# A change to a kernel

A Trainium2 kernel in raw Bass for eight cores. Each change is traced through the code before it is run; then its result is given, and at the end why.

## The inputs

The reference program's inputs, by name, type and shape, before any split over the cores:

~~~text
dense_ctx: float32 [512, 16]
ids: int32 [512, 64]
tbl_0: float32 [12500, 16]
tbl_1: float32 [1000, 16]
tbl_2: float32 [1000, 16]
tbl_3: float32 [125000, 16]
tbl_4: float32 [12500, 16]
tbl_5: float32 [1250, 16]
tbl_6: float32 [12500, 16]
tbl_7: float32 [125000, 16]
tbl_8: float32 [1000, 16]
tbl_9: float32 [1250, 16]
tbl_10: float32 [125000, 16]
tbl_11: float32 [12500, 16]
tbl_12: float32 [1250, 16]
tbl_13: float32 [125000, 16]
tbl_14: float32 [1250, 16]
tbl_15: float32 [1000, 16]
tbl_16: float32 [1250, 16]
tbl_17: float32 [1250, 16]
tbl_18: float32 [12500, 16]
tbl_19: float32 [1000, 16]
tbl_20: float32 [12500, 16]
tbl_21: float32 [12500, 16]
tbl_22: float32 [12500, 16]
tbl_23: float32 [125000, 16]
tbl_24: float32 [1250, 16]
tbl_25: float32 [12500, 16]
tbl_26: float32 [125000, 16]
tbl_27: float32 [1000, 16]
tbl_28: float32 [1250, 16]
tbl_29: float32 [1000, 16]
tbl_30: float32 [125000, 16]
tbl_31: float32 [1250, 16]
tbl_32: float32 [125000, 16]
tbl_33: float32 [12500, 16]
tbl_34: float32 [125000, 16]
tbl_35: float32 [1000, 16]
tbl_36: float32 [1250, 16]
tbl_37: float32 [1000, 16]
tbl_38: float32 [12500, 16]
tbl_39: float32 [12500, 16]
tbl_40: float32 [1250, 16]
tbl_41: float32 [125000, 16]
tbl_42: float32 [125000, 16]
tbl_43: float32 [12500, 16]
tbl_44: float32 [1250, 16]
tbl_45: float32 [1000, 16]
tbl_46: float32 [12500, 16]
tbl_47: float32 [125000, 16]
tbl_48: float32 [12500, 16]
tbl_49: float32 [1000, 16]
tbl_50: float32 [125000, 16]
tbl_51: float32 [12500, 16]
tbl_52: float32 [12500, 16]
tbl_53: float32 [1000, 16]
tbl_54: float32 [12500, 16]
tbl_55: float32 [1250, 16]
tbl_56: float32 [1000, 16]
tbl_57: float32 [1000, 16]
tbl_58: float32 [1000, 16]
tbl_59: float32 [1250, 16]
tbl_60: float32 [12500, 16]
tbl_61: float32 [1250, 16]
tbl_62: float32 [1250, 16]
tbl_63: float32 [1000, 16]
W_top1: float32 [400, 512]
b_top1: float32 [512]
W_top2: float32 [512, 256]
b_top2: float32 [256]
W_top3: float32 [256, 1]
L0_rec_W0: float32 [4096, 128]
L0_rec_W1: float32 [8192, 128]
L0_rec_W2: float32 [8192, 128]
~~~

## The kernel

This version passes the check below. Parts that the changes do not touch are left out, as marked.

~~~python
from contextlib import ExitStack
import numpy as np
import concourse.bass as bass
from concourse import mybir
ALU = mybir.AluOpType
ACT = mybir.ActivationFunctionType
AX = mybir.AxisListType
F32 = mybir.dt.float32
F32R = mybir.dt.float32r
I32 = mybir.dt.int32
CORES = 8
P = 128
B = 512
S = B // CORES
F = 64
D = 16
N = 128
TS = P // D
TILES = S // TS
H1, H2 = 512, 256
BLOCK = 32
GROUPS = [[0], [1], [2, 3], [4, 5], [6, 7]]
NG = len(GROUPS)
GROUP_OF = {t: g for g, tiles in enumerate(GROUPS) for t in tiles}
WIDE = max(len(tiles) for tiles in GROUPS) * P
WIDTH = [len(tiles) * P for tiles in GROUPS]
LOOKUPS = [len(tiles) * TS // 2 for tiles in GROUPS]
LOOKUP0 = [sum(LOOKUPS[:g]) for g in range(NG)]
TURN = 4
NT0 = BLOCK // 2 + 1
WARMUP = 9
TURN_LEAD = 2
TURNED = [1, 2, 3, 4, 8, 12, 16]
ZBUFS = 9
ZHBUFS = 4
SPLIT = [
# ... lines 37 to 42 left out
POOL_PRODUCTS = [[] for _ in GROUPS]
SPLITS = [(g, n) for g in range(NG) for n in SPLIT[g]]
SPLIT_INDEX = {gn: e for e, gn in enumerate(SPLITS)}
Z_INDEX = {}
for g in range(NG):
    for n in range(NT0):
        Z_INDEX[g, n] = sum((n in POOL_PRODUCTS[g]) == (m in POOL_PRODUCTS[h]) for h, m in Z_INDEX)
POOL_Z = [sum(len(POOL_PRODUCTS[h]) for h in range(g)) for g in range(NG + 1)]
DVE_Z = [g * NT0 - POOL_Z[g] for g in range(NG + 1)]
QUAD = 4
QUADS = F // QUAD
SLOTS = TILES * QUADS
YBANKS = 5
TMPS = 4
ROLES = [
    "DDFPPDPVPDPPDVPD",
    "FPDPPVPDPDPVPDPD",
    "FDPDPVPDPDPDPDPD",
    "FDPDPVPDPDPDPDPD",
    "FDPDPVPDPDPDPDPD",
    "FDPDPVPDPDPDPDPD",
    "FDPDPDPDPDPDPDDD",
    "FPDPDQQDQQQDDDDD",
]
ROLE = "".join(ROLES)
FIRST_D = [t * QUADS + ROLES[t].index("D") for t in range(TILES)]
ADD_LAG = 3
CHUNKS = 8
CH = F // CHUNKS
AHEAD = 3
WHOLE_QUADS = 11
EARLY = -1
HIGH_AT = [-1, 0, 1, 3, 4, 6, 8, 9]
LOW_AT = [1, 3, 13, 15, 17, 7, 9, 11]
HIGH_ORDER = sorted(range(CHUNKS), key=lambda c: HIGH_AT[c])
LOW_ORDER = sorted(range(CHUNKS), key=lambda c: LOW_AT[c])
HIGH0_AFTER = 1
BASE1_AT = 0
W0_SUM_AT = 8
def spread(g, head, tail):
    first, last = GROUPS[g - 1][0] * QUADS + head, (GROUPS[g - 1][-1] + 1) * QUADS - tail
    return [first + j * (last - first) // (STEPS - 1) for j in range(STEPS)]
LO_LAG, L0_LAG = 2, 5
STEPS = NT0 + L0_LAG
HEAD = [None, 5, 1, 5, 0]
TAIL = [None, 5, 5, 5, 5]
STEP_SLOT = [None] + [spread(g, HEAD[g], TAIL[g]) for g in range(1, NG)]
POOL_LEAD = 2
POOL_PRODUCTS_AT = {}
for g in range(1, NG):
    for n in POOL_PRODUCTS[g]:
        POOL_PRODUCTS_AT.setdefault(STEP_SLOT[g][n] - POOL_LEAD, []).append((g, n))
W0_HI_SLOT, W0_LO_SLOT = 22, 25
HALVES = 5
HALVES_SLOT = [None] + [GROUPS[g][0] * QUADS - HALVES for g in range(1, NG)]
XT_AT = [None, 4, 1, 5, 0]
XT_SLOT = [None] + [GROUPS[g - 1][0] * QUADS + XT_AT[g] for g in range(1, NG)]
FOLD_SLOTS = [5, 6, 7, 8]
H1_SLOT = 10
G_SLOT = [15] * (TILES - 1) + [13]
BD_SLOT = [12] * (TILES - 1) + [2]
SH = S // 2
LIN1_BEFORE = 2
LIN1_BANK = [3, 4, 0, 1]
H2_BANK = 2
NARROW = SLOTS - 2
L2_FROM = 122
L2_STEP = 13
L2_SECOND = F // 2
COLS = P // SH
LOOKUP_FROM = {3: 6, 4: 32}
LOOKUP_STEP = 2
LOOKUP_SLOT = {}
for g in LOOKUP_FROM:
    for k in range(LOOKUPS[g]):
        LOOKUP_SLOT.setdefault(LOOKUP_FROM[g] + LOOKUP_STEP * k, []).append((g, k))
EARLY_LOOKUPS = [(g, k) for g in range(NG) if g not in LOOKUP_FROM for k in range(LOOKUPS[g])]
def acc_ops():
    ops = [(k, 0, k) for k in range(SLOTS) if ROLE[k] == "D"]
    ops += [(v_slot(k), 1, k) for k in range(SLOTS) if ROLE[k] == "V"]
    return [k for _, _, k in sorted(ops)]
def v_slot(k):
    t = k // QUADS
    return min(k + (ADD_LAG if t < TILES - 1 else 1), (t + 1) * QUADS - 1)
ACC_INDEX = {k: e for e, k in enumerate(acc_ops())}
ACT_QUADS = [k for k in range(SLOTS) if ROLE[k] != "D"]
ACT_INDEX = {k: e for e, k in enumerate(ACT_QUADS)}
SECOND = [t * QUADS + ROLES[t].index("P") for t in range(TILES)]
POOL_QUADS = [k for k in range(SLOTS) if ROLE[k] == "P" and k not in SECOND]
CHAIN = {k: 1 if k // QUADS == TILES - 1 else sum(m // QUADS == k // QUADS and m < k for m in POOL_QUADS) % 2 for k in POOL_QUADS}
CHAIN_INDEX = {k: sum(m < k and CHAIN[m] == CHAIN[k] for m in POOL_QUADS) for k in POOL_QUADS}
SUM_QUADS = [k for k in range(SLOTS) if ROLE[k] == "Q"]
SUM_INDEX = {k: e for e, k in enumerate(SUM_QUADS)}
TMP_QUADS = [k for k in range(SLOTS) if ROLE[k] in "PVQ" and k not in SECOND]
TMP_INDEX = {k: e for e, k in enumerate(TMP_QUADS)}
CHUNKS_AT = {}
# ... lines 139 to 143 left out
TOP_SLOT, TOP_STEP = 98, 4
def accs_by(t):
    return sum(k < t * QUADS for k in ACC_INDEX)
def adds_by(t, chain):
    return sum(k < t * QUADS and CHAIN[k] == chain for k in POOL_QUADS)
def acts_by(t):
    return sum(k < t * QUADS for k in ACT_QUADS)
def tower(nc, tables, ids, mask, mask2, eye, eye2, eye4, w0a, w0b, w1, w2, dense, wt1, wt1d, bt1, wt2, bt2, wt3, y):
    with ExitStack() as ctx:
        def sb(name, shape, dt=F32):
            return ctx.enter_context(nc.sbuf_tensor(name, shape, dt))
        def psum(name, shape):
            return ctx.enter_context(nc.psum_tensor(name, shape, F32))
        def sem(name):
            return ctx.enter_context(nc.semaphore(name))
# ... lines 159 to 161 left out
        ident = sb("ident", [P, P])
# ... lines 163 to 167 left out
        xa = sb("xa", [P, 2, WIDE])
        xb = sb("xb", [P, 2, WIDE])
# ... lines 170 to 190 left out
        tmp = sb("tmp", [P, TMPS, QUAD * N])
# ... lines 192 to 202 left out
        yq = psum("yq", [P, YBANKS, QUAD * N])
        l0bank = psum("l0bank", [P, 512])
        gx = psum("gx", [P, 512])
        small = psum("small", [P, 512])
# ... lines 207 to 210 left out
        ones_ready = sem("ones_ready")
        looked_up = [sem(f"looked_up{g}") for g in range(NG)]
        ident_in = sem("ident_in")
        masks_in = sem("masks_in")
        w0_in = [sem("w0_in0"), sem("w0_in1"), sem("w0_in2")]
        w0_sum = [sem("w0_sum0"), sem("w0_sum1"), sem("w0_sum2")]
        w0_hi_ready = sem("w0_hi_ready")
        w0_lo_ready = sem("w0_lo_ready")
        w1_in = [sem(f"w1_in{c}") for c in range(CHUNKS)]
        w1_hi_ready = sem("w1_hi_ready")
        w1_lo_ready = sem("w1_lo_ready")
        w2_in = sem("w2_in")
        top_in = sem("top_in")
        base_act = sem("base_act")
        base1_act = sem("base1_act")
        base_dve = sem("base_dve")
        base_in = [None, None] + [sem(f"base_in{g}") for g in range(2, NG)]
        turned = sem("turned")
        z_ready = sem("z_ready")
        z_pool = sem("z_pool")
        z_used = sem("z_used")
        z_hi_ready = sem("z_hi_ready")
        z_lo_ready = sem("z_lo_ready")
        h0_whole_ready = sem("h0_whole_ready")
        h0_hi_ready = sem("h0_hi_ready")
        h0_lo_ready = sem("h0_lo_ready")
        h0_summed = sem("h0_summed")
        xt_ready = sem("xt_ready")
        xs_ready = sem("xs_ready")
# ... lines 240 to 265 left out
        stage = [w2_sb[:, c * CH:(c + 1) * CH, :] for c in range(CHUNKS)]
        w0b_sb = gbuf[:].rearrange("p i s -> p (i s)")[:, 0:(NT0 - 2) * N].rearrange("p (t n) -> p t n", n=N)
        w0_flat, z_flat = w0[:].rearrange("p t n -> p (t n)"), z[:].rearrange("p b c -> p (b c)")
        wt1_sb = w0_flat[:, 0:3 * H1].rearrange("p (k f) -> p k f", f=H1)
        wt1d_sb = w0_flat[0:D, 3 * H1:4 * H1]
        wt2_sb, wt3_sb, hid1, hid2, h2part = (
            z_flat[:, a:b].rearrange("p (k f) -> p k f", f=f) for a, b, f in
            ((0, 1024, H2), (1024, 1152, P), (1152, 1408, S), (1408, 1536, P), (1536, 1792, N)))
        wt3_sb, hid2 = wt3_sb[:, 0, :], hid2[:, 0, :]
        bt2_sb = z_flat[0:1, 1792:1792 + H2]
        W0_PARTS = [(1, 6), (6, 11), (11, NT0 - 1)]
        l0acc, xt = l0bank[:, 0:WIDE], l0bank[:, WIDE:]
        g_halves = [gx[:, 0:TS // 2 * F], small[:, 512 - TS // 2 * F:]]
        l2_out = [l0bank[:, 0:N], l0bank[:, N:2 * N]]
        lin1_out = [yq[:, bank, 0:S] for bank in LIN1_BANK]
        h2_out, lin2_out, y_out_bank = yq[:, H2_BANK, 0:S], small[:, 0:P], gx[0:1, 0:S]
        large_loads = [(wt1_sb[:, k, :], wt1[:, k, :]) for k in range(3)] + [(wt2_sb[:, k:k + 2, :], wt2[:, k:k + 2, :]) for k in (0, 2)]
        small_loads = [(wt1d_sb, wt1d), (bt1_sb[:], bt1), (bt2_sb, bt2),
                       (wt3_sb[0:S, :], wt3[0:1, :].to_broadcast([S, P])), (wt3_sb[S:P, :], wt3[1:2, :].to_broadcast([S, P])),
                       (dense_t[:], dense), (ident2[:], eye2), (ident4[:], eye4)]
        TOP_LOADED = 16 * (len(large_loads) + len(small_loads))
        block = ctx.enter_context(nc.Block())
        def raw_cols(g, rows):
            k = LOOKUP0[g]
            return raw[rows, k:k + LOOKUPS[g], :].rearrange("p k d -> p (k d)")
        def base_pieces(g):
            half, buf = WIDTH[g] // 2, g % 2
            pieces = []
            for h in range(2):
                cols, r0 = slice(h * half, (h + 1) * half), h * F
                pieces += [(xa[0:F, buf, cols], raw_cols(g, slice(r0, r0 + F))),
                           (xb[0:F, buf, cols], raw_cols(g, slice(r0, r0 + F))),
                           (xa[F:P, buf, cols], raw_cols(g, slice(r0, r0 + F))),
                           (xb[F:F + BLOCK, buf, cols], raw_cols(g, slice(r0 + BLOCK, r0 + F))),
                           (xb[F + BLOCK:P, buf, cols], raw_cols(g, slice(r0, r0 + BLOCK)))]
            return pieces
        def wait_product(engine, g, n):
            if n in POOL_PRODUCTS[g]:
                engine.wait_ge(z_pool, Z_INDEX[g, n] + 1)
            else:
                engine.wait_ge(z_ready, Z_INDEX[g, n] + 1)
        def make_product(engine, nc_engine, g, n, done):
            a, b = (0, TURN) if n == NT0 - 1 else (n // TURN, n % TURN)
            cols, zi = slice(0, WIDTH[g]), g * NT0 + n
            if n > 0 or g > 0:
                engine.wait_ge(turned, g * len(TURNED) + sum(m <= n for m in TURNED))
            if zi >= ZBUFS:
                engine.wait_ge(z_used, zi - ZBUFS + 1)
            in_a = xa_turned[:, a - 1, cols] if a else xa[:, g % 2, cols]
            in_b = xb_turned[:, b - 1, cols] if b else xb[:, g % 2, cols]
            nc_engine.tensor_tensor(z[:, zi % ZBUFS, cols], in_a, in_b, ALU.mult).then_inc(done, 1)
        def wait_base(engine, g):
            if g == 0:
                engine.wait_ge(base_act, 5)
                engine.wait_ge(base_dve, 5)
            elif g == 1:
                engine.wait_ge(base1_act, 10)
            else:
                engine.wait_ge(base_in[g], 16 * 10)
        def every_other_pair(ap, odd):
            return ap.rearrange("p (a b m) n -> p a b (m n)", b=2, m=2)[:, :, odd, :]
        def quads(sl):
            return sl.rearrange("p (m n) -> p m n", n=N)
        @block.sync
        def _(sp):
            sp.dma_start(ids_sb[:], ids).then_inc(ids_in, 16)
            for part, (a, b) in enumerate(W0_PARTS):
                if part == 2:
                    sp.wait_ge(lookups_issued, 1)
                first, last = (0 if part == 0 else a), (NT0 if b == NT0 - 1 else b)
                sp.dma_start(w0[:, first:last, :], w0a[:, first:last, :]).then_inc(w0_in[part], 16)
                sp.dma_start(w0b_sb[:, a - 1:b - 1, :], w0b[:, a - 1:b - 1, :]).then_inc(w0_in[part], 16)
                if part == 0:
                    sp.dma_start(ident[:], eye).then_inc(ident_in, 16)
            for c in range(CHUNKS):
                if c >= AHEAD:
                    sp.wait_ge(w1_in[c - AHEAD], 16)
                sp.dma_start(stage[c], w1[:, c * CH:(c + 1) * CH, :]).then_inc(w1_in[c], 16)
                if c == 0:
                    sp.dma_start(mask_sb[:], mask).then_inc(masks_in, 16)
                    sp.dma_start(half_mask[:], mask2).then_inc(masks_in, 16)
            def bring_base(g):
                sp.wait_ge(looked_up[g], 16 * LOOKUPS[g])
                sp.wait_ge(z_ready, DVE_Z[g - 1])
                if POOL_Z[g - 1] > 0:
                    sp.wait_ge(z_pool, POOL_Z[g - 1])
                sp.wait_ge(xt_ready, g - 1)
                for out, in_ in base_pieces(g):
                    sp.dma_start(out, in_).then_inc(base_in[g], 16)
            bring_base(2)
            sp.wait_ge(y_ready, WHOLE_QUADS)
            sp.wait_ge(w1_hi_ready, CHUNKS)
            sp.wait_ge(w1_lo_ready, len(LOW_ORDER))
            bring_base(3)
            for e in range(2 * CHUNKS):
                if e == W2_LATE:
                    bring_base(4)
                c = e // 2 * CH
                sp.wait_ge(y_ready, W2_SLOT + e * W2_STEP)
                sp.dma_start(every_other_pair(w2_sb[:, c:c + CH, :], e % 2), every_other_pair(w2[:, c:c + CH, :], e % 2)).then_inc(w2_in, 16)
            sp.wait_ge(z_used, NG * NT0)
            for out, in_ in small_loads:
                sp.dma_start(out, in_).then_inc(top_in, 16)
            for e, (out, in_) in enumerate(large_loads):
                sp.wait_ge(y_ready, TOP_SLOT + e * TOP_STEP)
                sp.dma_start(out, in_).then_inc(top_in, 16)
            sp.wait_ge(y_in_sbuf, 1)
            sp.dma_start(y, y_sb[:]).then_inc(y_out, 16)
            sp.wait_ge(y_out, 16)
        @block.gpsimd
        def _(pool):
            def lookup(g, k):
                col = LOOKUP0[g] + k
                nc.gpsimd.indirect_dma_start(out=raw[:, col, :], out_offset=None, in_=tables,
                                             in_offset=bass.IndirectOffsetOnAxis(ap=idx[:, col:col + 1], axis=0)
                                             ).then_inc(looked_up[g], 16)
            def block_diagonal(t):
                g = GROUP_OF[t]
                pool.wait_ge(xs_ready, g + 1)
                pool.wait_ge(xs_hi_ready, g + 1)
                if t == GROUPS[g][0]:
                    tiles = slice(t, t + len(GROUPS[g]))
                    nc.gpsimd.tensor_tensor(xs_lo[:, tiles, :], xs[:, tiles, :], xs_hi[:, tiles, :].bitcast(F32),
                                            ALU.subtract).then_inc(xs_lo_ready, 1)
                if t >= 2:
                    pool.wait_ge(g_ready, t - 1)
                pool.wait_ge(xs_lo_ready, g + 1)
                for out, in_ in ((bd_hi, xs_hi), (bd_lo, xs_lo)):
                    nc.gpsimd.tensor_tensor(out[:, t % 2], in_[:, t:t + 1, :].bitcast(F32).to_broadcast([P, TS // 2, F]),
                                            half_mask[:].unsqueeze(2).to_broadcast([P, TS // 2, F]), ALU.mult).then_inc(bd_ready, 1)
            def add(k):
                t = k // QUADS
                chain = CHAIN[k]
                pool.wait_ge(act_quad, ACT_INDEX[k] + 1)
                if CHAIN_INDEX[k] > 0:
                    pool.wait_ge(pool_add[chain], 16 * CHAIN_INDEX[k])
                nc.gpsimd.dma_start(acc_p[:, t % 2, chain, :], tmp[:, TMP_INDEX[k] % TMPS, :], accum_op=ALU.add
                                    ).then_inc(pool_add[chain], 16)
            def pool_sum_quad(k):
                acc = acc_p[:, (TILES - 1) % 2, 0, :]
                pool.wait_ge(act_quad, ACT_INDEX[k] + 1)
                if SUM_INDEX[k] > 0:
                    pool.wait_ge(pool_sum, SUM_INDEX[k])
                nc.gpsimd.tensor_tensor(acc, acc, tmp[:, TMP_INDEX[k] % TMPS, :], ALU.add).then_inc(pool_sum, 1)
            pool.wait_ge(ids_in, 16)
            nc.gpsimd.tensor_tensor(idx[:], ids_sb[:, 0:S // 2], ids_sb[:, S // 2:].to_broadcast([P, S // 2]), ALU.add).then_inc(idx_ready, 1)
            pool.wait_ge(idx_ready, 1)
            for n, (g, k) in enumerate(EARLY_LOOKUPS):
                if n == LOOKUPS[0]:
                    nc.gpsimd.memset(y_sb[:], 0.0).then_inc(lookups_issued, 1)
                lookup(g, k)
            pool.wait_ge(masks_in, 16 * 2)
            for s in range(SLOTS):
                if s % QUADS == BD_SLOT[s // QUADS]:
                    block_diagonal(s // QUADS)
                for g, n in POOL_PRODUCTS_AT.get(s, ()):
                    if n == POOL_PRODUCTS[g][0]:
                        wait_base(pool, g)
                    make_product(pool, nc.gpsimd, g, n, z_pool)
                for g, k in LOOKUP_SLOT.get(s, ()):
                    lookup(g, k)
                if s in CHAIN:
                    add(s)
                if s in SUM_INDEX:
                    pool_sum_quad(s)
            for g in range(NG):
                pool.wait_ge(looked_up[g], 16 * LOOKUPS[g])
        @block.scalar
        def _(act):
            def copy(out, in_, done):
                nc.scalar.activation(out, in_, ACT.Copy).then_inc(done, 1)
            def w1_high(c):
                act.wait_ge(w1_in[c], 16)
                copy(w1_hi[:, c * CH * N:(c + 1) * CH * N], stage[c].rearrange("p i n -> p (i n)"), w1_hi_ready)
            def high(g):
                act.wait_ge(z_used, (g + 1) * NT0)
                if g >= 2:
                    act.wait_ge(y_ready, (GROUPS[g - 2][-1] + 1) * QUADS)
                copy(h0_hi[:, g % 2, 0:WIDTH[g]], l0acc[:, 0:WIDTH[g]], h0_hi_ready)
            def x_out(g):
                act.wait_ge(xt_ready, g + 1)
                n = len(GROUPS[g])
                tiles, x = slice(GROUPS[g][0], GROUPS[g][0] + n), xt[:, 0:n * F].rearrange("p (t i) -> p t i", i=F)
                copy(xs[:, tiles, :], x, xs_ready)
                act.wait_ge(xs_ready, g + 1)
                copy(xs_hi[:, tiles, :], xs[:, tiles, :], xs_hi_ready)
            def z_high(g, n):
                i = SPLIT_INDEX[g, n]
                wait_product(act, g, n)
                if i >= ZHBUFS:
                    act.wait_ge(z_used, SPLITS[i - ZHBUFS][0] * NT0 + SPLITS[i - ZHBUFS][1] + 1)
                copy(z_hi[:, i % ZHBUFS, 0:WIDTH[g]], z[:, (g * NT0 + n) % ZBUFS, 0:WIDTH[g]], z_hi_ready)
            def scale(k):
                t, q = k // QUADS, k % QUADS
                if ROLE[k] == "F" or k == SECOND[t]:
                    act.wait_ge(xs_ready, GROUP_OF[t] + 1)
                    if t >= 2:
                        act.wait_ge(fold, 4 * (t - 2) + 2)
                    out = acc_p[:, t % 2, 0 if ROLE[k] == "F" else 1, :]
                else:
                    m = TMP_INDEX[k]
                    if m >= TMPS:
                        before = TMP_QUADS[m - TMPS]
                        if ROLE[before] == "P":
                            act.wait_ge(pool_add[CHAIN[before]], 16 * (CHAIN_INDEX[before] + 1))
                        elif ROLE[before] == "Q":
                            act.wait_ge(pool_sum, SUM_INDEX[before] + 1)
                        else:
                            act.wait_ge(acc_half, 2 * ACC_INDEX[before] + 2)
                    out = tmp[:, m % TMPS, :]
                act.wait_ge(y_ready, k + 1)
                for m in range(QUAD):
                    i = q * QUAD + m
                    ins = nc.scalar.activation(out[:, m * N:(m + 1) * N], yq[:, k % YBANKS, m * N:(m + 1) * N], ACT.Copy,
                                               scale=xs[:, t, i:i + 1])
                ins.then_inc(act_quad, 1)
            def g_out(t):
                act.wait_ge(g_ready, t + 1)
                for half in range(2):
                    s0 = t * TS + half * TS // 2
                    copy(gbuf[:, :, s0:s0 + TS // 2].rearrange("p i s -> p s i"), g_halves[half].rearrange("p (s i) -> p s i", i=F),
                         g_taken)
            def g_out_last(first, last):
                s0 = (TILES - 1) * TS
                copy(gbuf[:, first:last, s0:s0 + TS // 2].rearrange("p i s -> p s i"),
                     g_halves[0].rearrange("p (s i) -> p s i", i=F)[:, :, first:last], g_taken)
            def h1_high(t):
                act.wait_ge(fold, 4 * t + 4)
                if t >= 2:
                    act.wait_ge(g_ready, t - 1)
                copy(h1_hi[:, t % 2, :], h1[:, t % 2, :], h1_hi_ready)
            act.wait_ge(looked_up[0], 16 * LOOKUPS[0])
            for out, in_ in base_pieces(0)[1::2]:
                copy(out, in_, base_act)
            x_out(0)
            for e, c in enumerate(HIGH_ORDER):
                if e == HIGH0_AFTER:
                    act.wait_ge(z_used, NT0)
                    copy(h0_whole[:], l0acc[:, 0:P], h0_whole_ready)
                    high(0)
                if HIGH_AT[c] == EARLY:
                    w1_high(c)
            for s in range(SLOTS):
                t, q = s // QUADS, s % QUADS
                for c in HIGH_ORDER:
                    if HIGH_AT[c] == s:
                        w1_high(c)
                if s == BASE1_AT:
                    act.wait_ge(looked_up[1], 16 * LOOKUPS[1])
                    for out, in_ in base_pieces(1):
                        copy(out, in_, base1_act)
                if s == W0_HI_SLOT:
                    for part in range(len(W0_PARTS)):
                        act.wait_ge(w0_sum[part], 1)
                    copy(w0_hi[:], w0[:], w0_hi_ready)
                for g in range(1, NG):
                    if s == XT_SLOT[g] + 1:
                        x_out(g)
                if ROLE[s] != "D":
                    scale(s)
                if t >= 1 and q == H1_SLOT:
                    h1_high(t - 1)
                if t >= 2 and q == 0:
# ... lines 529 to 535 left out
                if s == (TILES - 1) * QUADS + G_SLOT[TILES - 1] + 1:
                    g_out(TILES - 2)
            act.wait_ge(l2_ready, 1)
            copy(h2part[:, 0, :], l2_out[0], h2part_ready)
            h1_high(TILES - 1)
            act.wait_ge(g_ready, TILES)
            g_out_last(0, L2_SECOND)
            g_out_last(L2_SECOND, F)
            act.wait_ge(g_taken_last, 2)
            copy(h1sum[:], small[:, 0:S], h2sum_ready)
            act.wait_ge(l2_ready, 2)
            copy(h2part[:, 1, :], l2_out[1], h2part_ready)
            act.wait_ge(top_in, TOP_LOADED)
            for m in range(0, H1 // P, 2):
                act.wait_ge(lin1, m + 1)
                nc.scalar.activation(hid1[:, m, :], lin1_out[m], ACT.Relu, bias=bt1_sb[:, m:m + 1]).then_inc(hid1_act, 1)
        @block.vector
        def _(dve):
            def w0_add(part):
                a, b = W0_PARTS[part]
                dve.wait_ge(w0_in[part], 32)
                nc.vector.tensor_tensor(w0[:, a:b, :], w0[:, a:b, :], w0b_sb[:, a - 1:b - 1, :], ALU.add).then_inc(w0_sum[part], 1)
            def w1_low(c):
                cols = slice(c * CH * N, (c + 1) * CH * N)
                dve.wait_ge(w1_hi_ready, HIGH_ORDER.index(c) + 1)
                nc.vector.tensor_tensor(w1_lo[:, cols], stage[c].rearrange("p i n -> p (i n)"), w1_hi[:, cols].bitcast(F32),
                                        ALU.subtract).then_inc(w1_lo_ready, 1)
            def turn(g, n):
                cols = slice(0, WIDTH[g])
                if n < TURN:
                    out, in_, by = xb_turned[:, n - 1, cols], xb[:, g % 2, cols], n
                elif n == NT0 - 1:
                    out, in_, by = xb_turned[:, TURN - 1, cols], xb[:, g % 2, cols], n
                else:
                    out, in_, by = xa_turned[:, n // TURN - 1, cols], xa[:, g % 2, cols], -n
                nc.vector.stream_shuffle(out, in_, [(u + by) % BLOCK for u in range(BLOCK)]).then_inc(turned, 1)
            def product(g, n):
                if n == 0:
                    wait_base(dve, g)
                    if g >= 1 and POOL_Z[g] > 0:
                        dve.wait_ge(z_pool, POOL_Z[g])
                    for first in range(1, TURN_LEAD):
                        turn(g, first)
                if n not in POOL_PRODUCTS[g]:
                    make_product(dve, nc.vector, g, n, z_ready)
                if n + TURN_LEAD in TURNED:
                    turn(g, n + TURN_LEAD)
            def z_low(g, n):
                i, cols = SPLIT_INDEX[g, n], slice(0, WIDTH[g])
                dve.wait_ge(z_hi_ready, i + 1)
                nc.vector.tensor_tensor(z_lo[:, i % ZHBUFS, cols], z[:, (g * NT0 + n) % ZBUFS, cols],
                                        z_hi[:, i % ZHBUFS, cols].bitcast(F32), ALU.subtract).then_inc(z_lo_ready, 1)
            def low(g):
                cols = slice(0, WIDTH[g])
                dve.wait_ge(h0_hi_ready, g + 1)
                nc.vector.tensor_tensor(h0_lo[:, g % 2, cols], l0acc[:, cols], h0_hi[:, g % 2, cols].bitcast(F32),
                                        ALU.subtract).then_inc(h0_lo_ready, 1)
                first = GROUPS[g][0] * TS
                nc.vector.tensor_reduce(h0sum[:, first:first + WIDTH[g] // D], l0acc[:, cols].rearrange("p (s d) -> p s d", d=D),
                                        AX.X, ALU.add).then_inc(h0_summed, 1)
            def h1_low(t):
                dve.wait_ge(h1_hi_ready, t + 1)
                nc.vector.tensor_tensor(h1_lo[:, t % 2, :], h1[:, t % 2, :], h1_hi[:, t % 2, :].bitcast(F32),
                                        ALU.subtract).then_inc(h1_lo_ready, 1)
            def accumulate(k):
# ... lines 601 to 603 left out
                if k >= NARROW:
                    for m in range(QUAD):
# ... lines 606 to 612 left out
                        if m % 2 == 1:
                            ins.then_inc(acc_half, 1)
                    return
                if k == NARROW - 1:
                    dve.wait_ge(fold, 4 * t + 1)
                if k == FIRST_D[t]:
                    dve.wait_ge(xs_ready, GROUP_OF[t] + 1)
                    if t >= 2:
                        dve.wait_ge(fold, 4 * (t - 1))
# ... lines 622 to 625 left out
                for m in range(QUAD):
# ... lines 627 to 631 left out
                    if m % 2 == 1:
                        ins.then_inc(acc_half, 1)
            def add(k):
                e, acc = ACC_INDEX[k], acc_d[:, (k // QUADS) % 2, :]
                dve.wait_ge(act_quad, ACT_INDEX[k] + 1)
                dve.wait_ge(acc_half, 2 * e)
                nc.vector.tensor_tensor(acc, acc, tmp[:, TMP_INDEX[k] % TMPS, :], ALU.add).then_inc(acc_half, 2)
            def fold_step(t, step):
                acc = acc_d[:, t % 2, :]
                if step < 2:
# ... lines 642 to 646 left out
                    dve.wait_ge(pool_add[step], 16 * adds_by(t + 1, step))
                    nc.vector.tensor_tensor(acc, acc, acc_p[:, t % 2, step, :], ALU.add).then_inc(fold, 1)
                elif step == 2:
                    dve.wait_ge(fold, 4 * t + 2)
                    nc.vector.tensor_tensor(acc[:, 0:2 * N], acc[:, 0:2 * N], acc[:, 2 * N:4 * N], ALU.add).then_inc(fold, 1)
                else:
                    dve.wait_ge(fold, 4 * t + 3)
                    if t >= 2:
                        dve.wait_ge(g_ready, t - 1)
                    nc.vector.tensor_tensor(h1[:, t % 2, :], acc[:, 0:N], acc[:, N:2 * N], ALU.add).then_inc(fold, 1)
            def fold_last(step):
                t = TILES - 1
                acc = acc_d[:, t % 2, :]
                if step == 0:
                    dve.wait_ge(acc_half, 2 * ACC_INDEX[NARROW - 1])
                    dve.wait_ge(act_quad, ACT_INDEX[SECOND[t]] + 1)
                    dve.wait_ge(pool_add[1], 16 * adds_by(TILES, 1))
                    nc.vector.tensor_tensor(acc, acc, acc_p[:, t % 2, 1, :], ALU.add).then_inc(fold, 1)
                elif step == 1:
                    dve.wait_ge(acc_half, 2 * (ACC_INDEX[NARROW - 1] + 1))
                    dve.wait_ge(pool_sum, len(SUM_QUADS))
                    nc.vector.tensor_tensor(acc, acc, acc_p[:, t % 2, 0, :], ALU.add).then_inc(fold, 1)
                elif step == 2:
                    dve.wait_ge(fold, 4 * t + 2)
                    nc.vector.tensor_tensor(acc[:, 0:2 * N], acc[:, 0:2 * N], acc[:, 2 * N:4 * N], ALU.add).then_inc(fold, 1)
                else:
                    dve.wait_ge(acc_half, 2 * accs_by(TILES))
                    dve.wait_ge(g_ready, t - 1)
                    nc.vector.tensor_tensor(h1[:, t % 2, :], acc[:, 0:N], acc[:, N:2 * N], ALU.add).then_inc(fold, 1)
            nc.vector.memset(acc_d[:, 0, :], 0.0).then_inc(warmup_ready, 1)
            nc.vector.memset(ones[:], 1.0).then_inc(ones_ready, 1)
            w0_add(0)
            w0_add(1)
            dve.wait_ge(looked_up[0], 16 * LOOKUPS[0])
            for out, in_ in base_pieces(0)[0::2]:
                nc.vector.tensor_copy(out, in_).then_inc(base_dve, 1)
            for n in range(NT0):
                if n == W0_SUM_AT:
                    w0_add(2)
                product(0, n)
            for c in LOW_ORDER:
                if LOW_AT[c] == EARLY:
                    w1_low(c)
            low(0)
            for s in range(SLOTS):
# ... lines 692 to 695 left out
                if s == W0_LO_SLOT:
                    dve.wait_ge(w0_hi_ready, 1)
                    nc.vector.tensor_tensor(w0_lo[:], w0[:], w0_hi[:].bitcast(F32), ALU.subtract).then_inc(w0_lo_ready, 1)
                if ROLE[s] == "D":
                    accumulate(s)
# ... lines 701 to 727 left out
            dve.wait_ge(h2turned, 1)
            nc.vector.tensor_copy(h2sum[:], h2_out).then_inc(h2sum_ready, 1)
            dve.wait_ge(top_in, TOP_LOADED)
            for m in range(1, H1 // P, 2):
                dve.wait_ge(lin1, m + 1)
                nc.vector.tensor_scalar(hid1[:, m, :], lin1_out[m], bt1_sb[:, m:m + 1], 0.0, ALU.add, ALU.max).then_inc(hid1_dve, 1)
            dve.wait_ge(lin2, 1)
            nc.vector.scalar_tensor_tensor(out=hid2, in0=lin2_out, scalar=0.0, in1=wt3_sb, op0=ALU.max, op1=ALU.mult,
                                           accum_out=y_half[:]).then_inc(y_half_ready, 1)
            dve.wait_ge(lin3, 1)
            nc.vector.tensor_copy(y_sb[:], y_out_bank).then_inc(y_in_sbuf, 1)
        @block.tensor
        def _(pe):
            def turn_x(g):
                if g == 1:
                    pe.wait_ge(base1_act, 10)
                elif g > 1:
                    pe.wait_ge(base_in[g], 16 * 10)
                if g > 0:
                    pe.wait_ge(h0_lo_ready, g)
                    pe.wait_ge(h0_summed, g)
                for j in range(len(GROUPS[g])):
                    ins = nc.tensor.transpose(xt[:, j * F:(j + 1) * F], xa[0:F, g % 2, j * P:(j + 1) * P], ident[0:F, 0:F])
                ins.then_inc(xt_ready, 1)
            def contract(g, n):
                zi, out = g * NT0 + n, l0acc[:, 0:WIDTH[g]]
                if n == 0:
                    pe.wait_ge(xs_ready, g + 1)
                first, last = n == 0, n == NT0 - 1
                if n in SPLIT[g]:
                    i = SPLIT_INDEX[g, n]
                    pe.wait_ge(z_lo_ready, i + 1)
                    if i == 0:
                        pe.wait_ge(w0_lo_ready, 1)
                    hi, lo = z_hi[:, i % ZHBUFS, 0:WIDTH[g]], z_lo[:, i % ZHBUFS, 0:WIDTH[g]]
                    nc.tensor.matmul(out, w0_hi[:, n, :], hi, start=first, stop=False)
                    nc.tensor.matmul(out, w0_lo[:, n, :], hi, start=False, stop=False)
                    nc.tensor.matmul(out, w0_hi[:, n, :], lo, start=False, stop=last).then_inc(z_used, 1)
                else:
                    wait_product(pe, g, n)
                    nc.tensor.matmul(out, w0[:, n, :], z[:, zi % ZBUFS, 0:WIDTH[g]], start=first, stop=last).then_inc(z_used, 1)
            def bank_free(k):
                if ROLE[k] == "D":
                    pe.wait_ge(acc_half, 2 * ACC_INDEX[k] + 2)
                else:
                    pe.wait_ge(act_quad, ACT_INDEX[k] + 1)
            def l2_free():
                pe.wait_ge(h0_summed, NG)
                pe.wait_ge(xs_ready, NG)
                pe.wait_ge(w2_in, 32 * CHUNKS)
                pe.wait_ge(g_taken, TILES)
            def quad(k):
                t, q = k // QUADS, k % QUADS
                g = GROUP_OF[t]
                if k < WHOLE_QUADS:
                    pe.wait_ge(h0_whole_ready, 1)
                    pe.wait_ge(w1_in[q * QUAD // CH], 16)
                if k == WHOLE_QUADS or q == 0 and g > 0 and t == GROUPS[g][0]:
                    pe.wait_ge(h0_lo_ready, g + 1)
                for c in CHUNKS_AT.get(k, ()):
                    pe.wait_ge(w1_lo_ready, LOW_ORDER.index(c) + 1)
                if k >= YBANKS:
                    bank_free(k - YBANKS)
                col = (t - GROUPS[g][0]) * P
                lhs, rhs = slice(col, col + P), slice(q * QUAD * N, (q + 1) * QUAD * N)
                bank = yq[:, k % YBANKS, :]
                if k < WHOLE_QUADS:
                    c, i = q * QUAD // CH, q * QUAD % CH
                    nc.tensor.matmul(bank, h0_whole[:], stage[c][:, i:i + QUAD, :].rearrange("p i n -> p (i n)"),
                                     start=True, stop=True).then_inc(y_ready, 1)
                    return
                nc.tensor.matmul(bank, h0_hi[:, g % 2, lhs], w1_hi[:, rhs], start=True, stop=False)
                nc.tensor.matmul(bank, h0_hi[:, g % 2, lhs], w1_lo[:, rhs], start=False, stop=False)
                nc.tensor.matmul(bank, h0_lo[:, g % 2, lhs], w1_hi[:, rhs], start=False, stop=True).then_inc(y_ready, 1)
            def layer2(half, i):
                rows = slice(i % COLS * SH, (i % COLS + 1) * SH)
                ins = nc.tensor.matmul(l2_out[half][rows, :], gbuf[:, i, half * SH:(half + 1) * SH], w2_sb[:, i, :],
                                       start=(i < COLS), stop=(i >= F - COLS))
                if i == F - 1:
                    ins.then_inc(l2_ready, 1)
            def h2_turn(half):
                pe.wait_ge(h2part_ready, half + 1)
                ins = nc.tensor.matmul(h2_out[:, half * SH:(half + 1) * SH], h2part[:, half, :], ident4[:], start=True, stop=True)
                if half == 1:
                    ins.then_inc(h2turned, 1)
            def lin1_h1(m):
                nc.tensor.matmul(lin1_out[m], wt1_sb[:, 1, m * P:(m + 1) * P], h1sum[:], start=False, stop=False)
            def g_product(t):
                pe.wait_ge(h1_hi_ready, t + 1)
                pe.wait_ge(bd_ready, 2 * (t + 1))
                if t >= 1:
                    pe.wait_ge(g_taken, 2 * t)
                terms = ((h1_hi, bd_hi), (h1_hi, bd_lo), (h1_lo, bd_hi))
                for e, (left, right) in enumerate(terms):
                    if left is h1_lo:
                        pe.wait_ge(h1_lo_ready, t + 1)
                    for half in range(2):
                        rows = slice(half * P // 2, (half + 1) * P // 2)
                        nc.tensor.matmul(g_halves[half], left[rows, t % 2, :], right[rows, t % 2].rearrange("p s i -> p (s i)"),
                                         start=(e == 0), stop=(e == len(terms) - 1))
                nc.tensor.matmul(small[:, t * TS:(t + 1) * TS], h1[:, t % 2, :], mask_sb[:], start=True, stop=True).then_inc(g_ready, 1)
            pe.wait_ge(warmup_ready, 1)
            for _ in range(WARMUP):
                nc.tensor.matmul(yq[:, 0, :], acc_d[:, 0, 0:P], acc_d[:, 0, :], start=True, stop=True)
            pe.wait_ge(ident_in, 16)
            pe.wait_ge(base_act, 5)
            pe.wait_ge(base_dve, 5)
            turn_x(0)
            for n in range(NT0):
                for part, (a, b) in enumerate(W0_PARTS):
                    if n == (0 if part == 0 else a):
                        pe.wait_ge(w0_sum[part], 1)
                contract(0, n)
            for s in range(SLOTS):
                t, q = s // QUADS, s % QUADS
                quad(s)
                if t >= 1 and q == G_SLOT[t]:
                    g_product(t - 1)
                for g in range(1, NG):
                    if s == XT_SLOT[g]:
                        turn_x(g)
                    for j in range(L0_LAG, STEPS):
                        if s == STEP_SLOT[g][j]:
                            contract(g, j - L0_LAG)
                for i in L2_FIELDS.get(s, ()):
                    if i == 0:
                        l2_free()
                    layer2(0, i)
            if len(L2_LATE) == F:
# ... lines 857 to 859 left out
            pe.wait_ge(top_in, TOP_LOADED)
            pe.wait_ge(h0_summed, NG)
            all_m = range(H1 // P)
            def lin1_first(m):
                bank_free(SLOTS - 1 - (SLOTS - 1 - LIN1_BANK[m]) % YBANKS)
                cols = slice(m * P, (m + 1) * P)
                nc.tensor.matmul(lin1_out[m], wt1_sb[:, 0, cols], h0sum[:], start=True, stop=False)
                nc.tensor.matmul(lin1_out[m], wt1d_sb[:, cols], dense_t[:], start=False, stop=False)
# ... lines 868 to 890 left out
            for m in all_m:
                nc.tensor.matmul(lin1_out[m], wt1_sb[:, 2, m * P:(m + 1) * P], h2sum[:], start=False, stop=True).then_inc(lin1, 1)
            for n in all_m:
                if n % 2 == 0:
# ... lines 895 to 897 left out
                for half in range(H2 // P):
                    ins = nc.tensor.matmul(lin2_out[half * S:(half + 1) * S, :], hid1[:, n, :], wt2_sb[:, n, half * P:(half + 1) * P],
                                           start=False, stop=(n == H1 // P - 1))
            ins.then_inc(lin2, 1)
            pe.wait_ge(y_half_ready, 1)
            nc.tensor.matmul(y_out_bank, y_half[:], ident2[:], start=True, stop=True).then_inc(lin3, 1)
def kernel(**inputs):
    import concourse.bacc as _bacc
# ... lines 906 to 911 left out
    quadrant, row = part // BLOCK, part % BLOCK
# ... lines 913 to 916 left out
    w0 = a["L0_rec_W0"]
    def by_rows(w, rows):
        return np.ascontiguousarray(w.reshape(-1, rows, w.shape[-1]).transpose(1, 0, 2))
    mask = (np.arange(P)[:, None] // D == np.arange(TS)).astype(np.float32)
# ... lines 921 to 933 left out
    for core in range(CORES):
        rows = slice(core * S, (core + 1) * S)
        ids, lookups, s0 = a["ids"][rows], [], 0
        for tiles in GROUPS:
# ... lines 938 to 943 left out
    args = [nc.dram_tensor(n, x.shape, mybir.dt.from_np(x.dtype), kind="ExternalInput").ap() for n, x in maps[0].items()]
    args.append(nc.dram_tensor("y_dram", (1, S), F32, kind="ExternalOutput").ap())
# ... lines 946 to 949 left out
~~~

## The check

Each version is built for the chip and then run in the instruction-level simulator with its race detector on. The run must end, and the outputs must be finite and agree with the reference within bounds. A version can fail by a data race, a semaphore race, a deadlock, NaN or inf, wrong values, a read of memory that it has not written, or a refusal by the build. The simulator fills memory that was never written with NaN and refuses most reads of bytes that still belong to an earlier tile.

## Change 1, to the kernel above

~~~diff
--- before.py
+++ after.py
@@ -55,8 +55,8 @@
 YBANKS = 5
 TMPS = 4
 ROLES = [
-    "DDFPPDPVPDPPDVPD",
-    "FPDPPVPDPDPVPDPD",
+    "DDFPPDPVPDPPDPPP",
+    "FPDPPPDPPDPPDPDD",
     "FDPDPVPDPDPDPDPD",
     "FDPDPVPDPDPDPDPD",
     "FDPDPVPDPDPDPDPD",
@@ -73,11 +73,11 @@
 WHOLE_QUADS = 11
 EARLY = -1
 HIGH_AT = [-1, 0, 1, 3, 4, 6, 8, 9]
-LOW_AT = [1, 3, 13, 15, 17, 7, 9, 11]
+LOW_AT = [1, 3, 14, 18, 20, 7, 9, 11]
 HIGH_ORDER = sorted(range(CHUNKS), key=lambda c: HIGH_AT[c])
 LOW_ORDER = sorted(range(CHUNKS), key=lambda c: LOW_AT[c])
-HIGH0_AFTER = 1
-BASE1_AT = 0
+HIGH0_AFTER = 0
+BASE1_AT = 2
 W0_SUM_AT = 8
 def spread(g, head, tail):
     first, last = GROUPS[g - 1][0] * QUADS + head, (GROUPS[g - 1][-1] + 1) * QUADS - tail
@@ -95,7 +95,7 @@
 W0_HI_SLOT, W0_LO_SLOT = 22, 25
 HALVES = 5
 HALVES_SLOT = [None] + [GROUPS[g][0] * QUADS - HALVES for g in range(1, NG)]
-XT_AT = [None, 4, 1, 5, 0]
+XT_AT = [None, 3, 1, 5, 0]
 XT_SLOT = [None] + [GROUPS[g - 1][0] * QUADS + XT_AT[g] for g in range(1, NG)]
 FOLD_SLOTS = [5, 6, 7, 8]
 H1_SLOT = 10
@@ -110,13 +110,14 @@
 L2_STEP = 13
 L2_SECOND = F // 2
 COLS = P // SH
+LATE_LOOKUPS = [(2, k) for k in range(LOOKUPS[2])]
 LOOKUP_FROM = {3: 6, 4: 32}
 LOOKUP_STEP = 2
 LOOKUP_SLOT = {}
 for g in LOOKUP_FROM:
     for k in range(LOOKUPS[g]):
         LOOKUP_SLOT.setdefault(LOOKUP_FROM[g] + LOOKUP_STEP * k, []).append((g, k))
-EARLY_LOOKUPS = [(g, k) for g in range(NG) if g not in LOOKUP_FROM for k in range(LOOKUPS[g])]
+EARLY_LOOKUPS = [(g, k) for g in range(2) for k in range(LOOKUPS[g])]
 def acc_ops():
     ops = [(k, 0, k) for k in range(SLOTS) if ROLE[k] == "D"]
     ops += [(v_slot(k), 1, k) for k in range(SLOTS) if ROLE[k] == "V"]
@@ -221,6 +222,8 @@
         w1_lo_ready = sem("w1_lo_ready")
         w2_in = sem("w2_in")
         top_in = sem("top_in")
+        select_ready = sem("select_ready")
+        selected = sem("selected")
         base_act = sem("base_act")
         base1_act = sem("base1_act")
         base_dve = sem("base_dve")
@@ -274,7 +277,9 @@
         wt3_sb, hid2 = wt3_sb[:, 0, :], hid2[:, 0, :]
         bt2_sb = z_flat[0:1, 1792:1792 + H2]
         W0_PARTS = [(1, 6), (6, 11), (11, NT0 - 1)]
-        l0acc, xt = l0bank[:, 0:WIDE], l0bank[:, WIDE:]
+        l0acc, xt, xt0 = l0bank[:, 0:WIDE], l0bank[:, WIDE:], yq[:, YBANKS - 1, 0:F]
+        xa_out, xb_out = gx[:, 0:P], small[:, 0:P]
+        select_a, select_b = tmp[:, TMPS - 1, 0:P], tmp[:, TMPS - 1, P:2 * P]
         g_halves = [gx[:, 0:TS // 2 * F], small[:, 512 - TS // 2 * F:]]
         l2_out = [l0bank[:, 0:N], l0bank[:, N:2 * N]]
         lin1_out = [yq[:, bank, 0:S] for bank in LIN1_BANK]
@@ -316,10 +321,10 @@
             nc_engine.tensor_tensor(z[:, zi % ZBUFS, cols], in_a, in_b, ALU.mult).then_inc(done, 1)
         def wait_base(engine, g):
             if g == 0:
-                engine.wait_ge(base_act, 5)
-                engine.wait_ge(base_dve, 5)
+                engine.wait_ge(base_act, 1)
+                engine.wait_ge(base_dve, 1)
             elif g == 1:
-                engine.wait_ge(base1_act, 10)
+                engine.wait_ge(base1_act, 2)
             else:
                 engine.wait_ge(base_in[g], 16 * 10)
         def every_other_pair(ap, odd):
@@ -414,6 +419,9 @@
                 if n == LOOKUPS[0]:
                     nc.gpsimd.memset(y_sb[:], 0.0).then_inc(lookups_issued, 1)
                 lookup(g, k)
+            pool.wait_ge(z_used, NT0)
+            for g, k in LATE_LOOKUPS:
+                lookup(g, k)
             pool.wait_ge(masks_in, 16 * 2)
             for s in range(SLOTS):
                 if s % QUADS == BD_SLOT[s // QUADS]:
@@ -445,7 +453,7 @@
             def x_out(g):
                 act.wait_ge(xt_ready, g + 1)
                 n = len(GROUPS[g])
-                tiles, x = slice(GROUPS[g][0], GROUPS[g][0] + n), xt[:, 0:n * F].rearrange("p (t i) -> p t i", i=F)
+                tiles, x = slice(GROUPS[g][0], GROUPS[g][0] + n), (xt[:, 0:n * F] if g > 0 else xt0).rearrange("p (t i) -> p t i", i=F)
                 copy(xs[:, tiles, :], x, xs_ready)
                 act.wait_ge(xs_ready, g + 1)
                 copy(xs_hi[:, tiles, :], xs[:, tiles, :], xs_hi_ready)
@@ -494,9 +502,16 @@
                 if t >= 2:
                     act.wait_ge(g_ready, t - 1)
                 copy(h1_hi[:, t % 2, :], h1[:, t % 2, :], h1_hi_ready)
-            act.wait_ge(looked_up[0], 16 * LOOKUPS[0])
-            for out, in_ in base_pieces(0)[1::2]:
-                copy(out, in_, base_act)
+            act.wait_ge(ident_in, 16)
+            for r0 in (0, F):
+                rows, mid, end = slice(r0, r0 + F), r0 + BLOCK, r0 + F
+                copy(select_a[rows, 0:F], ident[rows, r0:end], select_ready)
+                copy(select_a[rows, F:P], ident[rows, r0:end], select_ready)
+                copy(select_b[rows, 0:F], ident[rows, r0:end], select_ready)
+                copy(select_b[rows, F:F + BLOCK], ident[rows, mid:end], select_ready)
+                copy(select_b[rows, F + BLOCK:P], ident[rows, r0:mid], select_ready)
+            act.wait_ge(selected, 1)
+            copy(xa[:, 0, 0:P], xa_out, base_act)
             x_out(0)
             for e, c in enumerate(HIGH_ORDER):
                 if e == HIGH0_AFTER:
@@ -511,9 +526,10 @@
                     if HIGH_AT[c] == s:
                         w1_high(c)
                 if s == BASE1_AT:
-                    act.wait_ge(looked_up[1], 16 * LOOKUPS[1])
-                    for out, in_ in base_pieces(1):
-                        copy(out, in_, base1_act)
+                    act.wait_ge(selected, 3)
+                    copy(xa[:, 1, 0:P], xa_out, base1_act)
+                    act.wait_ge(selected, 4)
+                    copy(xb[:, 1, 0:P], xb_out, base1_act)
                 if s == W0_HI_SLOT:
                     for part in range(len(W0_PARTS)):
                         act.wait_ge(w0_sum[part], 1)
@@ -677,9 +693,8 @@
             nc.vector.memset(ones[:], 1.0).then_inc(ones_ready, 1)
             w0_add(0)
             w0_add(1)
-            dve.wait_ge(looked_up[0], 16 * LOOKUPS[0])
-            for out, in_ in base_pieces(0)[0::2]:
-                nc.vector.tensor_copy(out, in_).then_inc(base_dve, 1)
+            dve.wait_ge(selected, 2)
+            nc.vector.tensor_copy(xb[:, 0, 0:P], xb_out).then_inc(base_dve, 1)
             for n in range(NT0):
                 if n == W0_SUM_AT:
                     w0_add(2)
@@ -738,20 +753,30 @@
             nc.vector.tensor_copy(y_sb[:], y_out_bank).then_inc(y_in_sbuf, 1)
         @block.tensor
         def _(pe):
+            def select_rows(g):
+                pe.wait_ge(looked_up[g], 16 * LOOKUPS[g])
+                for out, select in ((xa_out, select_a), (xb_out, select_b)):
+                    for h in range(2):
+                        rows, cols = slice(h * F, (h + 1) * F), slice(h * F, (h + 1) * F)
+                        ins = nc.tensor.matmul(out[:, cols], select[rows, :], raw_cols(g, rows), start=True, stop=True)
+                    ins.then_inc(selected, 1)
             def turn_x(g):
+                if g == 0:
+                    pe.wait_ge(base_act, 1)
+                    nc.tensor.transpose(xt0, xa[0:F, 0, 0:P], ident[0:F, 0:F]).then_inc(xt_ready, 1)
+                    return
                 if g == 1:
-                    pe.wait_ge(base1_act, 10)
+                    pe.wait_ge(base1_act, 2)
                 elif g > 1:
                     pe.wait_ge(base_in[g], 16 * 10)
-                if g > 0:
-                    pe.wait_ge(h0_lo_ready, g)
-                    pe.wait_ge(h0_summed, g)
+                pe.wait_ge(h0_lo_ready, g)
+                pe.wait_ge(h0_summed, g)
                 for j in range(len(GROUPS[g])):
                     ins = nc.tensor.transpose(xt[:, j * F:(j + 1) * F], xa[0:F, g % 2, j * P:(j + 1) * P], ident[0:F, 0:F])
                 ins.then_inc(xt_ready, 1)
             def contract(g, n):
                 zi, out = g * NT0 + n, l0acc[:, 0:WIDTH[g]]
-                if n == 0:
+                if n == 0 and g > 0:
                     pe.wait_ge(xs_ready, g + 1)
                 first, last = n == 0, n == NT0 - 1
                 if n in SPLIT[g]:
@@ -786,6 +811,8 @@
                     pe.wait_ge(h0_lo_ready, g + 1)
                 for c in CHUNKS_AT.get(k, ()):
                     pe.wait_ge(w1_lo_ready, LOW_ORDER.index(c) + 1)
+                if k == YBANKS - 1:
+                    pe.wait_ge(xs_ready, 1)
                 if k >= YBANKS:
                     bank_free(k - YBANKS)
                 col = (t - GROUPS[g][0]) * P
@@ -830,8 +857,8 @@
             for _ in range(WARMUP):
                 nc.tensor.matmul(yq[:, 0, :], acc_d[:, 0, 0:P], acc_d[:, 0, :], start=True, stop=True)
             pe.wait_ge(ident_in, 16)
-            pe.wait_ge(base_act, 5)
-            pe.wait_ge(base_dve, 5)
+            pe.wait_ge(select_ready, 10)
+            select_rows(0)
             turn_x(0)
             for n in range(NT0):
                 for part, (a, b) in enumerate(W0_PARTS):
@@ -844,6 +871,8 @@
                 if t >= 1 and q == G_SLOT[t]:
                     g_product(t - 1)
                 for g in range(1, NG):
+                    if g == 1 and s == BASE1_AT:
+                        select_rows(g)
                     if s == XT_SLOT[g]:
                         turn_x(g)
                     for j in range(L0_LAG, STEPS):
~~~

### Trace

1. The diff, hunk by hunk.
- ROLES rows 0 and 1 change: more P, the V at 13 of row 0 goes, and both V of row 1 go. This moves `tmp`, `acc_p`, `pool_add` and `acc_half` indices.
- LOW_AT for chunks 2, 3, 4 becomes 14, 18, 20; HIGH0_AFTER 0; BASE1_AT 2; XT_AT[1] 3.
- LATE_LOOKUPS holds group 2, issued on the gpsimd queue after `z_used` 17.
- New semaphores `select_ready` and `selected`.
- Aliases: `xt0` is yq bank 4, `xa_out` is in gx, `xb_out` is in small, and the selectors are in `tmp` slot 3.
- `wait_base` counts become 1, 1 and 2.
- ACT builds selectors and copies PSUM to `xa` (and `xb` for group 1). DVE copies `xb` for group 0.
- PE: `select_rows`, a new `turn_x(0)`, a weaker wait in `contract`, and a wait in `quad(4)`.

2. Selectors. Ten ACT copies take `ident[rows, ...]` after `ident_in` 16. Partitions match in each copy. For r0=0 and 64 they fill columns 0:64 and 64:128 of `select_a`, and 0:64, 64:96 and 96:128 of `select_b`, so all 128 rows by 256 columns are written. PE waits `select_ready` 10, exactly the ten increments, so no read meets unwritten bytes.

3. Values. The matmul gives out[m,n] = sum over k of select[k,m]·raw[k,n]. `select_a` yields raw rows r0..r0+63 twice, as the old xa pieces did. `select_b[rows, F:F+BLOCK] = ident[rows, mid:end]` yields rows r0+32.., and the last block rows r0..r0+31, as the old xb pieces did. LOOKUPS[0]=LOOKUPS[1]=4, so `raw_cols` is 4·16=64 columns and `cols` is 64 wide. lhsT is [64,128], rhs [64,64], out [128,64]: legal shapes, all SBUF in and PSUM out. Copies out of PSUM are fp32 on ACT and DVE, also legal.

4. Do the two halves of `select_rows` collide? h=0 uses rows 0-63 and h=1 rows 64-127, and both write one bank (gx, then small) with M=128. The Trainium skill's PSUM page says different row tiles must not write one bank at the same time, and that software must keep them apart; `g_product` puts its halves in two banks. Here there is no wait between the halves. The tensor-engine page says MATMULs start and complete in program order, but also that row tiles run concurrently, so that does not exclude overlap. The columns are disjoint and the engine is one queue, so no byte is written by both. The h=1 `start=True` clears the h=0 bits, but nothing accumulates onto h=0. This stays an open hazard of silicon; whether the race detector models it is not settled by the code.

5. Group 0 handover. The second matmul of xa raises `selected` to 1; ACT waits 1 and reads gx while PE writes small, another bank. DVE waits 2 and reads small. PE's `turn_x(0)` waits `base_act` 1, then transposes `xa[0:F, 0, 0:P]` into `xt0`, [128,64]. DVE's `wait_base` needs `base_act` 1 and `base_dve` 1. The counts agree.

6. PE no longer waits `base_dve`: may `select_rows(1)` overwrite small while DVE still reads it? `contract(0,0)` waits `z_ready` 1, from a product that DVE issued after `wait_ge(base_dve, 1)`. That chain orders the rewrite. For gx, PE waited `base_act` itself.

7. `xt0` in bank 4. Warm-up used bank 0 only; quads 0..3 use banks 0..3. `quad(4)` waits `xs_ready` 1, raised by the ACT copy that reads `xt0`. The second copy of `x_out` reads `xs`. `contract(0,0)` writes l0bank, which no longer holds group 0's transpose, so dropping its `xs_ready` wait opens nothing. For g=1 the wait for 2 remains.

8. Group 1. PE slot 2: `quad(2)`, then `select_rows(1)` waits `looked_up[1]` 64 and raises `selected` to 3 and 4. ACT slot 2 waits 3, copies xa, waits 4, copies xb. PE slot 3: `turn_x(1)` waits `base1_act` 2, `h0_lo_ready` 1 and `h0_summed` 1. ACT slot 4 runs `x_out(1)`. DVE group 1 products begin at slot 5 with `wait_base` 2. `quad(2)` needs only `h0_whole_ready` and `w1_in`, so no cycle forms. The next writer of gx and small is `g_product(0)` at slot 31, past PE's own `base1_act` wait.

9. `tmp` slot 3. TMP_QUADS starts 4, 6, 7, 8, so ACT's first `scale` into slot 3 is k=8. `scale(8)` has m=3 and no wait of its own. ACT waited `selected` 4 at slot 2, after the last selector read, so the overwrite is ordered.

10. Roles. Row 0 has F at 2, second P at 3, pool adds at 4,6,8,10,11,13,14,15, chains 0,1,0,1,... . Row 1 has F 16, second 17, adds 19,20,21,23,24,26,27,29. Each chain's first add follows its seed in ACT order, through `act_quad`. Each add waits 16·CHAIN_INDEX. `scale(13)` has m=6 and waits for k=7, V: accumulator order is 0,1,5,9,7, so `acc_half` 10, raised by DVE at slot 10. DVE needs no ACT slot 13 to reach it. Tile 0's folds run at DVE slots 21..24 and wait four adds per chain; slot 15 needs only `y_ready` 16. `accumulate` and part of `fold_step` are left out; the printed counts derive from the same tables.

11. LOW_AT. The order stays 0,1,5,6,7,2,3,4. Chunk 5 is first needed at quad 11 (low at 7), chunk 2 at 20 (low at 14), chunk 3 at 22 (18), chunk 4 at 24 (20). DVE slot 20 needs no quad at 24 or later, so PE's wait clears. CHUNKS_AT itself is left out. HIGH0_AFTER 0 makes ACT wait `z_used` 17 before the first `w1_high`; PE's group 0 contractions need no `w1_hi`. No cycle.

12. Late lookups. gpsimd waits `z_used` 17, then issues 8 lookups on `looked_up[2]`; sync's `bring_base(2)` waits 128. Its xa buffer 0 is free by `z_ready` 17 and `xt_ready` 1. PE's group 0 contractions do not need group 2, and `turn_x(2)` is at slot 17. `LOOKUP_FROM` still covers 3 and 4, so every group is looked up once. `lookups_issued` still fires at n=4 of 8.

13. Weighing. No certain fault was met: counts, selector contents, aliases and slot order close. The riskiest access is step 4's pair of row tiles in one bank. It would be met first, at the first `select_rows`, as a bank conflict, if counted. Next is `tmp` slot 3, closed by `act.wait_ge(selected, 4)`. The forecast is a pass, with the bank conflict as the main alternative.

Verdict before the run: it passes the check (chance of passing: 69 in 100).

### Result

The version failed with a data race.

~~~text
PsumBankConflict: PSUM bank conflict (core 0): PE WRITE(gx) and the earlier PE WRITE(gx) both use PSUM bank 6, partitions 0-31, and nothing orders them: the earlier instruction is PE instruction #10 and engine PE is only synchronized with PE instructions through #0. PSUM collision: two Tensor Engine matmuls from different row tiles (stationary operands at SBUF partitions 0 and 64, tiling mode 64x128) write the same PSUM bank quadrant (partitions 0-127 and 0-127) without ordering. The PE array runs different row tiles of one tiling mode concurrently; on trn2 this is NRT error 1004 (PSUM_COLLISION) at 4 or more fp32 columns per matmul and silently wrong sums at 1-2 columns.
Prior Instruction I-2018 :  PE Matmult wait:S[looked_up0]>=64 out=[dt.float32@gx_set:[[512, 128], [1, 64]]] in=[dt.float32@raw_set:[[512, 64], [1, 64]], dt.float32@tmp_set+1536:[[2048, 64], [1, 128]]] start_tensor_calc=True stop_tensor_calc=True tile_size=(64, 128) tile_position=(0, 0) 
Current Instruction I-2019 :  PE Matmult out=[dt.float32@gx_set+64:[[512, 128], [1, 64]]] in=[dt.float32@raw_set+32768:[[512, 64], [1, 64]], dt.float32@tmp_set+132608:[[2048, 64], [1, 128]]] start_tensor_calc=True stop_tensor_calc=True tile_size=(64, 128) tile_position=(64, 0)  update:S[selected]++1
~~~

## Trying a fix

Step 4 found this fault: I-2018 and I-2019 are `select_rows(0)`'s halves, row tiles (0, 0) and (64, 0), both writing `gx` unordered. The `small` pair and group 1 repeat it. A completion wait between halves keeps all the bank assignments.

~~~diff
--- before.py
+++ after.py
@@ -225,4 +225,5 @@
         select_ready = sem("select_ready")
         selected = sem("selected")
+        half_selected = sem("half_selected")
         base_act = sem("base_act")
         base1_act = sem("base1_act")
@@ -756,8 +757,12 @@
             def select_rows(g):
                 pe.wait_ge(looked_up[g], 16 * LOOKUPS[g])
-                for out, select in ((xa_out, select_a), (xb_out, select_b)):
+                for e, (out, select) in enumerate(((xa_out, select_a), (xb_out, select_b))):
                     for h in range(2):
+                        if h == 1:
+                            pe.wait_ge(half_selected, 2 * g + e + 1)
                         rows, cols = slice(h * F, (h + 1) * F), slice(h * F, (h + 1) * F)
                         ins = nc.tensor.matmul(out[:, cols], select[rows, :], raw_cols(g, rows), start=True, stop=True)
+                        if h == 0:
+                            ins.then_inc(half_selected, 1)
                     ins.then_inc(selected, 1)
             def turn_x(g):
~~~

Each first half raises `half_selected` on completion and the second waits for 1, 2, 3 or 4, so no two row tiles overlap in `gx` or `small`. Each count is raised just before its wait, so no deadlock arises, and `selected` still ends at 4. Group 1's rewrite is ordered through `base_act` and the product chain. The remaining risk is a fault hidden behind the first, in the new roles or in left-out lines. Chance of passing: 82 in 100.

The patched version passed the check.

The run confirms that ordering the two halves of each pair removes the conflict, and that no second fault hid behind it under this check; the patched version was not run on a chip. The patch cures the fault: a second half now starts only after its first half has completed. It gives up the overlap of the two row tiles within each pair, four times in all, and keeps the change otherwise whole.

## Why change 1 failed

The deciding rule is on the PSUM page of the Trainium skill: different row tiles may not write one bank × quadrant at the same time, and software must order them. Disjoint columns do not help.

Before the change these lines needed no such order: the group 0 and group 1 bases were made by ACT and DVE copies, and `g_product` sent its row halves to two banks.

A chip would be harmed: the page reports error 1004 at four or more fp32 columns, and each matmul here writes 64.

The trace in hindsight. Step 4 found the exact pair and quoted the rule, then left it as "an open hazard of silicon" and doubted the detector; step 13 forecast a pass. The trace treated "The columns are disjoint and the engine is one queue" as mitigation. The PSUM page guards by bank × quadrant, not by address, and its collision between row tiles is a collision within the TensorE queue itself. The printed code sufficed: `rows` starts at 0 and 64, `out` is one bank, and no wait stands between.

Step 9 also erred in saying `scale(8)` "has m=3 and no wait of its own": it has no slot-reuse wait, but `act.wait_ge(y_ready, k + 1)` remains. Its ordering by `selected` 4 holds in the failing version and in the patched version. Step 10 erred too in saying that slot 15 "needs only `y_ready` 16": `scale(15)` has m=8 and reuses the `tmp` slot of k=10, so it also waits `pool_add[1]` 32; this wait closes no cycle and has no part in the failure.

To carry over. When a change adds matmuls in different row tiles of one tiling mode, such as 64-row stationary operands that start at SBUF partitions 0 and 64, check that no two of them write the same PSUM bank and quadrant unless a wait, directly or through another engine, or an explicit drain orders the later after the earlier one's completion, even if their columns are disjoint.
